# Deformable convolution with batch norm and SiLU, then branched spectral sequence mixing

A Trainium2 kernel in raw Bass, and a series of changes to it. Each change is traced through the code, then its result is given.

The kernel handles two pairs of images in `NQ` = 8 blocks of 256 pixels, and each block has two rounds `r = 2 * q + p`. Pool gathers corner rows from DRAM tables into `G`. The vector engine weighs them into `V`, the tensor engine transposes them into `val_ps` and `tail_ps`, the scalar engine copies them to `vT`, and the tensor engine convolves them. The vector engine then applies the SiLU, adds the residual into `x_tok` and normalises into `u_tok`, `u_hi` and `u_lo`. In each of 8 passes the tensor engine filters these blocks with 16 filters and accumulates the mixed products, the lag terms and the residual in `acc_ps`, and in all but the last it also hosts the next block's rounds. Counting semaphores between the engines order every buffer, several of them preloaded with `START` = 2.

## The inputs

The reference program's inputs, by name, type and shape:

~~~text
x: float32 [4, 64, 32, 32]
L0_conv_offset_w: float32 [18, 64, 3, 3]
L0_conv_offset_b: float32 [18]
L0_conv_mask_w: float32 [9, 64, 3, 3]
L0_conv_mask_b: float32 [9]
L0_conv_weight: float32 [64, 64, 3, 3]
L0_conv_bn_gamma: float32 [64]
L0_conv_bn_beta: float32 [64]
L0_conv_bn_mean: float32 [64]
L0_conv_bn_var: float32 [64]
L0_ffn_sigma: float32 [16]
L0_ffn_phi: float32 [2048, 16]
L0_ffn_M_u: float32 [4, 3, 64, 64]
L0_ffn_M_phi_plus: float32 [4, 16, 64, 64]
L0_ffn_M_phi_minus: float32 [4, 16, 64, 64]
L0_ffn_log_weights: float32 [4]
L0_ffn_gumbel: float32 [4]
~~~

## The kernel

This version passes the check below. Parts that the changes do not touch are left out, as marked.

~~~python
import numpy as np
import concourse.bass as bass
from concourse import mybir
from contextlib import ExitStack
F32, F16, I32 = mybir.dt.float32, mybir.dt.float16, mybir.dt.int32
ALU, ACT, AX = mybir.AluOpType, mybir.ActivationFunctionType, mybir.AxisListType
P = 128
B, C, H, W = 4, 64, 32, 32
T = H * W
BP = B // 2
NJ = T // (2 * P)
NQ = BP * NJ
NR = 2 * NQ
BLK = 4
TAPS = 9
NOFF = 3 * TAPS
NCH = 32
ROW = 4 * C
SIDE = H + 1
PH, PW = H + 2, W + 2
K = 16
HALF = T // 2
BRANCHES = 4
HLEN = HALF + 2
HPAD = P + 2
HROW = HPAD + HALF + 2
START = 2
LN1_EPS, LN2_EPS, BN_EPS = 1e-6, 1e-5, 1e-5
U_SCALE = 32.0
PHI_SCALE = 256.0
SEGS = [(0, HALF // 8), (HALF // 8, HALF // 4), (HALF // 4, HALF // 2), (HALF // 2, HALF)]
RSQRT_SEED = float(0x5F3759DF)
TAP_HALVES = (range(0, 5), range(5, 9))
NCOL = P + 1
WARM_UP = 9
HOSTED_AT = ((3, 4, 5, 10), (11, 12, 13, 15))
def metaformer_kernel(nc, x, offset_w, offset_b, mask_w, mask_b, weight, gamma, beta, mean, var,
                      sigma, phi, m_u, m_plus, m_minus, log_weights, gumbel, ident_in, grid_in, first_row_in, out):
    ctx = ExitStack()
    with ctx:
        def sb(name, shape, dt=F32):
            return ctx.enter_context(nc.sbuf_tensor(name, shape, dt))
        def sem(name):
            return ctx.enter_context(nc.semaphore(name))
        def dram(name, shape, dt=F32):
            return nc.dram_tensor(name, shape, dt, kind="Internal").ap()
        def ap(a, offset, dims):
            return bass.AP(a.tensor, offset, dims)
        padded = dram("padded", [B, PH, PW, C])
        table = [dram(f"corner_table{i}", [2 * SIDE * SIDE, ROW]) for i in range(BP)]
# ... lines 51 to 63 left out
        bn_row = sb("bn_row", [P, 4, C])
        x_tok = sb("x_tok", [P, NQ, 2, 2, C])
        stat = sb("stat", [P, 6, 16])
        offs = sb("offs", [P, NQ, BLK, NOFF])
        mask = sb("mask", [P, NQ, BLK, TAPS])
        pos = sb("pos", [P, BLK, TAPS, 2])
        pos_i = sb("pos_i", [P, BLK, TAPS, 2], I32)
        corner = sb("corner", [P, BLK, TAPS, 2])
        frac = sb("frac", [P, BLK, TAPS, 2])
        anti = sb("anti", [P, BLK, TAPS, 2])
        my = sb("my", [P, 2, BLK, TAPS])
        idx_f = sb("idx_f", [P, BLK, TAPS])
        idx = sb("idx", [P, 2, BLK, TAPS], I32)
        G = sb("G", [P, BLK, TAPS, ROW])
        V = sb("V", [P, 2, TAPS * C])
        vT = sb("vT", [P, 2, 5, P])
        y_chan = sb("y_chan", [P, P])
        expo = sb("expo", [P, 2, C])
        sil = sb("sil", [P, 2, C])
        cen = sb("cen", [P, 2, C])
        sq = sb("sq", [P, 2, C])
        st2 = sb("st2", [P, 6, 2])
        u_tok = sb("u_tok", [P, 2 * C])
        u_hi = sb("u_hi", [P, NQ, 2, 2, C], F16)
        u_lo = sb("u_lo", [P, NQ, 2, 2, C], F16)
# ... lines 89 to 107 left out
        w_raw = filt[0:C, late + 7432:late + 8008]
        x_ch = mixw_flat[:, 0:BP * T].rearrange("c (b t) -> c b t", b=BP)
        x_rev = mixw_flat[:, BP * T:2 * BP * T].rearrange("c (b t) -> c b t", b=BP)
        w_off_dup = mixw_flat[0:NOFF, 4096:5248].rearrange("o (t h c) -> o t h c", t=TAPS, h=2)
        w_off_raw = mixw_flat[0:NOFF, 5248:5824]
        f_rows = mixw_flat[0:K, 5824:5824 + 2 * HROW].bitcast(F16).rearrange("k (p h c) -> k p h c", p=2, h=2)
        phi_sb = mixw_flat[:, 7112:7240].rearrange("s (j p k) -> s j p k", j=NJ, p=2)
        n_uT = sb("n_uT", [P, 2 * BP * (1 + HALF)])
        n_tok = n_uT[:, 0:NQ * 4 * C].rearrange("s (q b p c) -> s q b p c", q=NQ, b=2, p=2)
        uT = n_uT[:].rearrange("c (p b a) -> c p b a", p=2, b=BP)
        bank = [ctx.enter_context(nc.psum_tensor(f"bank{i}", [P, 512], F32)) for i in range(8)]
        conv_ps, acc_ps = bank[0:2], bank[2:4]
        val_ps, tail_ps = bank[4:6], bank[6]
        off_bank = (bank[7], bank[4])
        scale_ps = bank[5]
        wts = bank[7][:, 0:2 * BLK * TAPS * 4].rearrange("s (z k t n) -> s z k t n", z=2, k=BLK, t=TAPS)
        tok_ps = [a[:, 256:256 + P] for a in acc_ps]
        y_ps, y_chan_ps = tail_ps[:, 256:256 + 2 * C], tail_ps[:, 384:384 + P]
        s_x = [sem(f"s_x{i}") for i in range(BP)]
        s_ident, s_const, s_woff, s_w, s_bn, s_phi, s_mats, s_small = (
            sem(n) for n in ("s_ident", "s_const", "s_woff", "s_w", "s_bn", "s_phi", "s_mats", "s_small"))
        ones_ready = sem("ones_ready")
        zeroed, border_stored, padded_stored = sem("zeroed"), sem("border_stored"), [sem(f"padded_stored{i}") for i in range(BP)]
        table_stored = [sem(f"table_stored{i}") for i in range(BP)]
        x_reversed = sem("x_reversed")
        x_turned, x_copied, n_ready, n_turned, n_copied = (
# ... lines 134 to 157 left out
        N_SMALL = 3
        N_MATS = 5 * BRANCHES
        block = ctx.enter_context(nc.Block())
        def load_matrices(engine, i, m):
            for r in range(BRANCHES):
                for kh in range(2):
                    engine.dma_start(m_raw[C * kh:C * kh + C, r, i, :].rearrange("d (k e) -> d k e", k=8),
                                     ap(m, (r * K + 8 * kh) * C * C, [[C, C], [C * C, 8], [1, C]])).then_inc(s_mats, 16)
        @block.sync
        def _(sp):
            sp.dma_start(ident_swap[:], ident_in).then_inc(s_ident, 16)
            for bp in range(BP):
                sp.dma_start(x_ch[:, bp, :], ap(x, bp * 2 * C * T, [[T, P], [1, T]])).then_inc(s_x[bp], 16)
            sp.dma_start(w_off_raw[0:2 * TAPS, :], ap(offset_w, 0, [[C * TAPS, 2 * TAPS], [1, C * TAPS]])).then_inc(s_woff, 16)
            sp.dma_start(w_off_raw[2 * TAPS:NOFF, :], ap(mask_w, 0, [[C * TAPS, TAPS], [1, C * TAPS]])).then_inc(s_woff, 16)
            sp.dma_start(grid[:], grid_in).then_inc(s_const, 16)
            sp.dma_start(first_row[:], first_row_in).then_inc(s_const, 16)
            sp.dma_start(off_bias[:, 0:2 * TAPS], ap(offset_b, 0, [[0, P], [1, 2 * TAPS]])).then_inc(s_const, 16)
            sp.dma_start(off_bias[:, 2 * TAPS:NOFF], ap(mask_b, 0, [[0, P], [1, TAPS]])).then_inc(s_const, 16)
            sp.dma_start(phi_sb, ap(phi, 0, [[2 * K, P], [2 * P * K, NJ], [1, 2 * K]]).rearrange("s j (p k) -> s j p k", p=2)
                         ).then_inc(s_phi, 16)
# ... lines 179 to 202 left out
            def load_filters(ks):
                for k in ks:
                    sp.dma_start(filt_h[:, k].rearrange("s p h c -> s (p h) c"),
                                 ap(hankel, k * 4 * HROW + HPAD - 2 - (P - 1), [[1, P], [HROW, 4], [1, HLEN]])
                                 ).then_inc(filt_loaded[k], 16)
# ... lines 208 to 214 left out
            sp.wait_ge(mats_summed, 4 * BRANCHES)
            sp.wait_ge(off_turned, BP)
            sp.wait_ge(w_ready, 2)
            load_filters(range(8, K))
        @block.gpsimd
        def _(pool):
# ... lines 221 to 223 left out
            for bp in range(BP):
                pool.wait_ge(table_stored[bp], 16 * 4)
                for q in range(4 * bp, 4 * bp + 4):
                    pool.wait_ge(idx_ready, q + 1)
                    for k in range(BLK):
                        pool.wait_ge(v_ready[k % 2], START + 2 * q + k // 2 - 1)
                        pool.sem_inc(pool_marks, 1)
                        for tap in range(TAPS):
# ... lines 232 to 236 left out
        def _(dve):
            steps = [0]
            def link(ins):
                steps[0] += 1
                ins.then_inc(dve_step, 1)
                dve.wait_ge(dve_step, steps[0])
            def rsqrt(y, v, t):
                link(dve.tensor_scalar(t.bitcast(I32), v.bitcast(I32), 1, None, ALU.logical_shift_right))
                link(dve.tensor_scalar(y.bitcast(I32), t.bitcast(I32), -1.0, RSQRT_SEED, ALU.mult, ALU.add))
                for _ in range(3):
                    link(dve.scalar_tensor_tensor(t, y, -0.5, y, ALU.mult, ALU.mult))
                    link(dve.tensor_tensor(t, t, v, ALU.mult))
                    link(dve.scalar_tensor_tensor(y, t, 1.5, y, ALU.add, ALU.mult))
            for s in (*v_ready, y_used):
                dve.sem_inc(s, START)
            dve.memset(ones[:], 1.0).then_inc(ones_ready, 1)
            dve.memset(f_rows, 0.0)
            for bp in range(BP):
                dve.wait_ge(s_x[bp], 16)
                dve.tensor_copy(x_rev[:, bp, :], x_ch[:, bp, ::-1]).then_inc(x_reversed, 1)
            dve.wait_ge(s_woff, 32)
            raw = w_off_raw.rearrange("o (c t) -> o t c", t=TAPS)
            dve.tensor_copy(w_off_dup[:, :, 0, :], raw)
            dve.tensor_copy(w_off_dup[:, :, 1, :], raw).then_inc(woff_ready, 1)
            def normalise_pixels(bp):
                qs = slice(4 * bp, 4 * bp + 4)
                xs = x_tok[:, qs].rearrange("s q p b c -> s (q p b) c")
                ns = n_tok[:, qs, :, ::-1].rearrange("s q b p c -> s q p b c")
                tmp = V[:].rearrange("s b n -> s (b n)")[:, 0:16 * C].rearrange("s (g c) -> s g c", c=C)
                cent = vT[:].rearrange("s b m n -> s (b m n)")[:, 0:16 * C].rearrange("s (g c) -> s g c", c=C)
                dve.wait_ge(x_copied, 2 * (bp + 1))
                link(dve.tensor_reduce(stat[:, 0, :], xs, AX.X, ALU.add))
                link(dve.tensor_scalar(stat[:, 1, :], stat[:, 0, :], 1.0 / C, None, ALU.mult))
                link(dve.tensor_tensor(cent, xs, stat[:, 1, :].unsqueeze(2).broadcast_to([P, 16, C]), ALU.subtract))
                link(dve.tensor_tensor(tmp, cent, cent, ALU.mult))
                link(dve.tensor_reduce(stat[:, 2, :], tmp, AX.X, ALU.add))
                link(dve.tensor_scalar(stat[:, 3, :], stat[:, 2, :], 1.0 / C, LN1_EPS, ALU.mult, ALU.add))
                rsqrt(stat[:, 4, :], stat[:, 3, :], stat[:, 5, :])
                c5 = cent.rearrange("s (q p b) c -> s q p b c", q=4, p=2)
                r5 = stat[:, 4, :].rearrange("s (q p b) -> s q p b", q=4, p=2)
                for p in range(2):
                    last = dve.tensor_tensor(n_tok[:, qs, :, 1 - p, :], c5[:, :, p], r5[:, :, p].unsqueeze(3).broadcast_to([P, 4, 2, C]), ALU.mult)
                last.then_inc(n_ready, 1)
            def offsets(bp):
                dve.wait_ge(off_turned, bp + 1)
                for b2 in range(2):
                    dst = offs[:, 4 * bp:4 * bp + 4, b2::2, :].rearrange("s (g j) p n -> s g (j p) n", g=2)
                    src = off_bank[bp][:, 256 * b2:256 * b2 + 256].rearrange("s (m g n) -> s g m n", m=4, g=2)
                    last = dve.tensor_tensor(dst, grid[:].rearrange("s (g m) n -> s g m n", g=2), src[:, :, :, 0:NOFF], ALU.subtract)
                last.then_inc(off_copied, 1)
                dve.wait_ge(off_copied, bp + 1)
            def masks(bp):
                m = mask[:, 4 * bp:4 * bp + 4].rearrange("s q k t -> s (q k t)")
                dve.wait_ge(mask_exp, bp + 1)
                link(dve.tensor_scalar(m, m, 1.0, None, ALU.add))
                link(dve.reciprocal(m, m))
# ... lines 293 to 314 left out
            def branch_logits():
                dve.wait_ge(s_small, 16 * N_SMALL)
                link(dve.tensor_tensor(br[:, 2, :], br[:, 0, :], br[:, 1, :], ALU.add))
                link(dve.tensor_reduce(br[:, 3, 0:1], br[:, 2, :], AX.X, ALU.max))
                dve.tensor_scalar(br[:, 4, :], br[:, 2, :], br[:, 3, 0:1], None, ALU.subtract).then_inc(br_ready, 1)
                for r in range(BRANCHES):
                    dve.memset(br[:, 8, r:r + 1], float(BRANCHES - r))
# ... lines 322 to 342 left out
            def spectrum_scales():
                rsqrt(sig[:, 1, :], sig[:, 0, :], sig[:, 2, :])
                link(dve.tensor_tensor(sig[:, 1, :], sig[:, 1, :], sig[:, 0, :], ALU.mult))
                rsqrt(sig[:, 3, :], sig[:, 1, :], sig[:, 2, :])
                link(dve.tensor_tensor(sig[:, 3, :], sig[:, 3, :], sig[:, 1, :], ALU.mult))
# ... lines 348 to 363 left out
            def filter_rows():
# ... lines 365 to 376 left out
                link(dve.reciprocal(f_max[:, 2:3], f_max[:, 1:2]))
                dve.tensor_scalar(f_diag[:], ident[0:K, 0:K], f_max[:, 2:3], None, ALU.mult).then_inc(diag_ready, 1)
            def weigh(q, p, b2):
                k = 2 * p + b2
                dve.wait_ge(gathered[k], 16 * TAPS * (q + 1))
                g = G[:, k].rearrange("s t (n c) -> s (t n) c", c=C)
                w = wts[:, q % 2, k].rearrange("s t n -> s (t n)").unsqueeze(2).broadcast_to([P, 4 * TAPS, C])
                link(dve.tensor_tensor(g, g, w, ALU.mult))
                link(dve.tensor_tensor(G[:, k, :, 0:2 * C], G[:, k, :, 0:2 * C], G[:, k, :, 2 * C:4 * C], ALU.add))
                if b2 == 0:
                    dve.wait_ge(val_turned, START + 2 * q + p)
                dve.tensor_tensor(V[:, b2].rearrange("s (t c) -> s t c", c=C), G[:, k, :, 0:C], G[:, k, :, C:2 * C], ALU.add
                                  ).then_inc(v_ready[b2], 1)
            def activate(q, p):
                r = 2 * q + p
                x2 = x_tok[:, q, p]
                dve.wait_ge(y_exp, r + 1)
                link(dve.tensor_scalar(expo[:], expo[:], 1.0, None, ALU.add))
                link(dve.reciprocal(sil[:], expo[:]))
                dve.tensor_tensor(sil[:], y_ps.rearrange("s (b c) -> s b c", b=2), sil[:], ALU.mult).then_inc(y_used, 1)
                dve.wait_ge(y_used, START + r + 1)
                link(dve.tensor_tensor(x2, x2, sil[:], ALU.add))
            def normalise(q, p):
# ... lines 400 to 409 left out
                rsqrt(st2[:, 4, :], st2[:, 3, :], st2[:, 5, :])
                dve.wait_ge(u_turned, START + r)
                link(dve.tensor_tensor(u, cen[:],
                                       st2[:, 4, :].unsqueeze(2).broadcast_to([P, 2, C]), ALU.mult))
                link(dve.tensor_scalar(hi, u, U_SCALE, None, ALU.mult))
                dve.scalar_tensor_tensor(lo, u, U_SCALE, hi, ALU.mult, ALU.subtract).then_inc(u_ready, 1)
            def finish(q, p):
                activate(q, p)
                normalise(q, p)
# ... lines 419 to 427 left out
            normalise_pixels(1)
            dve.wait_ge(n_ready, BP)
            dve.memset(vT[C:C + 1, :, 4, :], 1.0).then_inc(ones_ready, 1)
            main_weights()
            weigh(0, 0, 0)
            offsets(1)
            positions(1)
            weigh(0, 0, 1)
            dve.wait_ge(n_turned, 4)
            dve.wait_ge(padded_stored[1], 16 * 2 * NJ)
            dve.memset(uT[:, :, :, 0:1], 0.0).then_inc(uT_zeroed, 1)
            dve.wait_ge(f_scale_ready, 1)
            dve.scalar_tensor_tensor(f_scale[:], scale_ps[:, 0:K], 1.0 / U_SCALE, sig[:, 3, :], ALU.mult, ALU.mult
                                     ).then_inc(f_scale_done, 1)
            weigh(0, 1, 0)
            finish(0, 0)
            weigh(0, 1, 1)
            masks(1)
            weigh(1, 0, 0)
            finish(0, 1)
            weigh(1, 0, 1)
            for q in range(1, NQ):
                if q + 1 < NQ:
                    positions(q + 1)
                weigh(q, 1, 0)
                finish(q, 0)
                weigh(q, 1, 1)
# ... lines 455 to 460 left out
        def _(act):
            for i, v in enumerate((sigma, log_weights, gumbel)):
                dst = sig[:, 0, :] if i == 0 else br[:, i - 1, :]
                act.dma_start(dst, ap(v, 0, [[0, P], [1, K if i == 0 else BRANCHES]])).then_inc(s_small, 16)
            act.dma_start(w_raw, ap(weight, 0, [[C * TAPS, C], [1, C * TAPS]])).then_inc(s_w, 16)
            for i, v in enumerate((gamma, var)):
                act.dma_start(bn_col[:, i:i + 1], ap(v, 0, [[1, C], [1, 1]])).then_inc(s_bn, 16)
            for i, v in enumerate((gamma, beta, mean, var)):
                act.dma_start(bn_row[C:C + 1, i, :], ap(v, 0, [[C, 1], [1, C]])).then_inc(s_bn, 16)
            for s in (u_copied, *conv_copied):
                act.sem_inc(s, START)
            act.wait_ge(ones_ready, 1)
            act.activation(f_max[:, 0:1], ones[:, 0:1], ACT.Exp)
            for g in range(4):
                bp, jj = divmod(g, 2)
                act.wait_ge(x_turned, g + 1)
                act.copy(x_tok[:, 4 * bp + 2 * jj:4 * bp + 2 * jj + 2].rearrange("s q p b c -> s (q p b c)"),
                         bank[g][:]).then_inc(x_copied, 1)
            act.wait_ge(woff_turned, 1)
            act.wait_ge(zeroed, 2)
            act.copy(w_off[:, :, 0:NOFF], bank[6][:, 0:TAPS * NOFF].rearrange("c (t n) -> c t n", t=TAPS)).then_inc(woff_copied, 1)
            load_matrices(act, 1, m_minus)
            for r in range(BRANCHES):
                act.dma_start(mu_raw[:, r, :].rearrange("d (i e) -> d i e", i=3),
                              ap(m_u, r * 3 * C * C, [[C, C], [C * C, 3], [1, C]])).then_inc(s_mats, 16)
            def lay_out_normalised(bp):
                for jj in range(2):
                    act.wait_ge(n_turned, 2 * bp + jj + 1)
                    for p in range(2):
                        last = act.copy(n_pad[:, bp, 17 - 16 * jj:33 - 16 * jj, 2 - p:2 - p + W - 1:2],
                                        bank[2 + jj][:, 256 * p:256 * p + 256].rearrange("c (y x) -> c y x", x=16))
                    last.then_inc(n_copied, 1)
            def lay_out_offsets(bp):
                act.wait_ge(off_done, bp + 1)
                if bp:
                    act.wait_ge(off_turned, bp)
                act.copy(off_ch[:, 0, :], bank[0][:])
                act.copy(off_ch[:, 1, :], bank[1][:]).then_inc(off_laid, 1)
            def exp_masks(bp):
                act.wait_ge(off_copied, bp + 1)
                qs = slice(4 * bp, 4 * bp + 4)
                act.activation(mask[:, qs].rearrange("s q k t -> s (q k) t"),
                               offs[:, qs].rearrange("s q k n -> s (q k) n")[:, :, 2 * TAPS:NOFF], ACT.Exp).then_inc(mask_exp, 1)
# ... lines 504 to 509 left out
            for r in range(BRANCHES):
                for b in range(4):
                    act.wait_ge(mats_summed, 4 * r + b + 1)
                    act.copy(mixw[:, 3 - r, b // 2, 512 * (b % 2):512 * (b % 2) + 512], bank[b][:]).then_inc(mats_ready, 1)
                act.wait_ge(mu_summed, r + 1)
                act.copy(mu[:, 3 - r].rearrange("d i e -> d (i e)"), bank[6][:, 0:3 * C]).then_inc(mu_ready, 1)
            lay_out_normalised(1)
            lay_out_offsets(1)
            act.wait_ge(w_turned, 1)
            act.copy(w_main[:, 0:4, :], bank[6][:, 0:4 * C].rearrange("k (t o) -> k t o", t=4))
            act.copy(w_main[0:C, 4, :], bank[6][0:C, 4 * C:5 * C]).then_inc(w_copied, 1)
            def copy_values(r):
                act.wait_ge(val_turned, START + r + 1)
                for b2 in range(2):
                    act.copy(vT[:, b2, 0:4, :], val_ps[b2][:].rearrange("k (m s) -> k m s", m=4))
                act.copy(vT[0:C, :, 4, :], tail_ps[0:C, 0:256].rearrange("k (b s) -> k b s", b=2)).then_inc(val_copied, 1)
            def copy_convolved(r):
                act.wait_ge(y_convolved, r + 1)
                act.copy(y_chan[:], y_chan_ps).then_inc(y_copied, 1)
            def exp_y(r):
                act.wait_ge(y_done, r + 1)
                act.wait_ge(y_used, START + r)
                act.activation(expo[:], y_ps.rearrange("s (b c) -> s b c", b=2), ACT.Exp, scale=-1.0).then_inc(y_exp, 1)
            def copy_tokens(r):
                q, p = divmod(r, 2)
                act.wait_ge(u_turned, START + r + 1)
                act.copy(uT[:, p, q // NJ, 1 + P * (q % NJ):1 + P * (q % NJ) + P],
                         tok_ps[q % 2]).then_inc(u_copied, 1)
            copy_values(0)
            copy_convolved(0)
            exp_y(0)
            exp_masks(1)
            act.wait_ge(uT_zeroed, 1)
            copy_tokens(0)
            copy_values(1)
            copy_convolved(1)
            exp_y(1)
            copy_tokens(1)
            act.wait_ge(f_scale_done, 1)
            def copy_products(n, k):
                for b2 in range(2):
                    act.wait_ge(conv_done[b2], K * n + k + 1)
                    if n % NJ == 0:
                        act.activation(u_conv[:, k % 2, b2], conv_ps[b2][:, 0:2 * P].rearrange("c (p a) -> c p a", p=2), ACT.Copy,
                                       scale=f_scale[:, k:k + 1]).then_inc(conv_copied[b2], 1)
                        continue
                    for src in range(2):
                        half = slice(C * src, C * src + C)
                        c = conv_ps[b2][half, :]
                        first, stride = ((1, NCOL), (NCOL, 1 - NCOL))[src]
                        c = bass.AP(c.tensor, c.offset + first, [c.ap[0], [stride, 2], [1, P]])
                        last = act.activation(u_conv[half, k % 2, b2], c, ACT.Copy, scale=f_scale[half, k:k + 1])
                    last.then_inc(conv_copied[b2], 1)
            for n in range(NQ):
                for k in range(K):
                    copy_products(n, k)
                    if n == NQ - 1:
                        continue
                    for p, (values_at, y_at, turn_at, tokens_at) in enumerate(HOSTED_AT):
                        r = 2 * n + 2 + p
                        if k == values_at:
                            copy_values(r)
                        if k == y_at:
                            copy_convolved(r)
                        if k == turn_at:
                            exp_y(r)
                        if k == tokens_at:
                            copy_tokens(r)
                act.wait_ge(pass_mixed, n + 1)
                if n >= 2:
                    act.wait_ge(out_stored[n % 2], 16 * (n // 2))
                act.copy(o_sb[:, n % 2, :].rearrange("e (a p) -> e p a", p=2),
                         acc_ps[n % 2][:, 0:2 * P].rearrange("e (p a) -> e p a", p=2)).then_inc(out_copied, 1)
                act.wait_ge(out_copied, n + 1)
                act.dma_start(ap(out, (n // NJ) * 2 * C * T + 2 * P * (n % NJ), [[T, P], [1, 2 * P]]),
                              o_sb[:, n % 2, :]).then_inc(out_stored[n % 2], 16)
            for stored in out_stored:
                act.wait_ge(stored, 16 * NQ // 2)
        @block.tensor
        def _(pe):
            for s in (val_turned, u_turned):
# ... lines 591 to 611 left out
            def keep_warm(n):
                for _ in range(n):
                    pe.matmul(bank[6][:, 0:3 * P], ident, ident_swap[:].rearrange("s m c -> s (m c)"), start=True, stop=True)
            def turn_normalised(bp):
                pe.wait_ge(n_ready, bp + 1)
                pe.wait_ge(x_copied, 4)
                if bp:
                    pe.wait_ge(mats_ready, 4 * BRANCHES)
                for jj in range(2):
                    for j2 in range(2):
                        for p in range(2):
                            for b2 in range(2):
                                last = pe.matmul(bank[2 + jj][C * b2:C * b2 + C, 256 * p + P * (1 - j2):256 * p + P * (1 - j2) + P],
                                                 n_tok[:, 4 * bp + 2 * jj + j2, b2, 1 - p, :], ident, start=True, stop=True)
                    last.then_inc(n_turned, 1)
            def convolve_offsets(bp):
# ... lines 628 to 631 left out
                for t in range(len(TAP_HALVES[0])):
                    for b2 in range(2):
                        for tg in range(2):
# ... lines 635 to 638 left out
                            for jj in range(2):
# ... lines 640 to 643 left out
                                group = NCH * (2 * tg + jj)
                                last = pe.matmul(bank[b2][group:group + NCH, :], w_off[half, tap, :], a,
                                                 start=(t == 0), stop=(tap == TAP_HALVES[tg][-1]))
                last.then_inc(off_done, 1)
            def turn_offsets(bp):
                pe.wait_ge(off_laid, bp + 1)
                if bp:
                    pe.wait_ge(off_copied, bp)
                for b2 in range(2):
                    for j2 in range(2):
                        for p in range(2):
                            col = 64 * (4 * b2 + 2 * j2 + p)
                            src = 256 * (1 - p) + P * (1 - j2)
                            last = pe.matmul(off_bank[bp][:, col:col + 64], off_ch[:, b2, src:src + P], fold, start=True, stop=True)
                last.then_inc(off_turned, 1)
            pe.wait_ge(woff_copied, 1)
            keep_warm(WARM_UP)
            turn_normalised(0)
            keep_warm(1)
            convolve_offsets(0)
# ... lines 664 to 666 left out
            for r in range(BRANCHES):
                for p in range(2):
                    for kh in range(2):
# ... lines 670 to 675 left out
                        pe.matmul(bank[b][:], w_diag[rows, r, 1 + p, :], m_raw[rows, r, 1],
                                  start=False, stop=(r == BRANCHES - 1), skip_group_check=True).then_inc(mats_summed, 1)
                if r:
                    pe.wait_ge(mu_ready, r)
                pe.matmul(bank[6][:, 0:3 * C], w_diag[0:C, r, 0, :], mu_raw[:, r, :], start=(r == 0),
                          stop=(r == BRANCHES - 1), skip_group_check=True).then_inc(mu_summed, 1)
            turn_normalised(1)
            convolve_offsets(1)
            turn_offsets(1)
            pe.wait_ge(w_ready, 2)
            pe.wait_ge(mu_ready, BRANCHES)
            for m in range(5):
                rows = min(P, (TAPS - 2 * m) * C)
                last = pe.transpose(bank[6][0:rows, C * m:C * m + C], w_scaled[:, P * m:P * m + rows], ident[0:C, 0:C])
            last.then_inc(w_turned, 1)
            pe.wait_ge(diag_ready, 1)
            pe.matmul(scale_ps[:, 0:K], ones[:], f_diag[:], start=True, stop=True).then_inc(f_scale_ready, 1)
            def turn_values(r):
                for b2 in range(2):
                    pe.wait_ge(v_ready[b2], START + r + 1)
                pe.wait_ge(y_used, START + r)
                for b2 in range(2):
                    for m in range(4):
                        pe.transpose(val_ps[b2][:, P * m:P * m + P], V[:, b2, P * m:P * m + P], ident)
                    last = pe.transpose(tail_ps[0:C, P * b2:P * b2 + P], V[:, b2, 4 * P:4 * P + C], ident)
                last.then_inc(val_turned, 1)
            def convolve_values(r):
                pe.wait_ge(val_copied, r + 1)
                pe.sem_inc(pe_marks, 1)
                for m in range(5):
                    rows = min(P, (TAPS - 2 * m) * C + 1)
                    for b2 in range(2):
                        last = pe.matmul(y_chan_ps[C * b2:C * b2 + C, :], w_main[0:rows, m, :], vT[0:rows, b2, m, :],
                                         start=(m == 0), stop=(m == 4))
                last.then_inc(y_convolved, 1)
            def turn_convolved(r):
                pe.wait_ge(y_copied, r + 1)
                pe.transpose(y_ps, y_chan[:], ident).then_inc(y_done, 1)
            def turn_tokens(r):
                pe.wait_ge(u_ready, r + 1)
                pe.wait_ge(u_copied, START + r)
                pe.matmul(tok_ps[r // 2 % 2], u_tok[:], swap, start=True, stop=True).then_inc(u_turned, 1)
            pe.wait_ge(w_copied, 1)
            pe.wait_ge(ones_ready, 2)
            pe.wait_ge(f_scale_done, 1)
            for r in range(2):
                turn_values(r)
                convolve_values(r)
                turn_convolved(r)
                turn_tokens(r)
            for n in range(NQ):
                bp, j = divmod(n, NJ)
                seg0, nseg = unit_ranges(j)
                acc = acc_ps[n % 2]
                ranges = [(s, max(SEGS[s][0], P * j) - P * j, min(SEGS[s][1], P * j + P) - P * j)
                          for s in range(seg0, seg0 + nseg)]
                def convolve(k):
                    if n == 0:
                        pe.wait_ge(filt_loaded[k], 16)
                    for b2 in range(2):
                        pe.wait_ge(conv_copied[b2], START + K * n + k)
                        if j == 0:
                            for e, (u, part) in enumerate(((u_hi, 0), (u_hi, 1), (u_lo, 0))):
                                for src in range(2):
                                    h = filt_h[:, k, src, part, 2 - src:2 - src + P]
                                    h = bass.AP(h.tensor, h.offset, [h.ap[0], [(1, -1)[src] * 2 * HLEN + src, 2], [1, P]])
                                    last = pe.matmul(conv_ps[b2][C * src:C * src + C, 0:2 * P].rearrange("c (p a) -> c p a", p=2),
                                                     u[:, NJ * bp, b2, src], h, start=(e == 0), stop=(e == 2))
                            last.then_inc(conv_done[b2], 1)
                            continue
                        for j2 in range(j + 1):
                            c0 = 1 + P * (j - j2)
                            for e, (u, part) in enumerate(((u_hi, 0), (u_hi, 1), (u_lo, 0))):
                                h = filt_h[:, k, :, part, c0:c0 + NCOL]
                                last = pe.matmul(conv_ps[b2][:, 0:2 * NCOL].rearrange("c (t a) -> c t a", t=2),
                                                 u[:, NJ * bp + j2, b2].rearrange("s p c -> s (p c)"), h,
                                                 start=(j2 == 0 and e == 0), stop=(j2 == j and e == 2))
                        last.then_inc(conv_done[b2], 1)
                def mix(k):
                    for b2 in range(2):
                        pe.wait_ge(conv_copied[b2], START + K * n + k + 1)
                    pe.sem_inc(pe_marks, 1)
                    for s, a0, a1 in ranges:
                        for p in range(2):
                            for b2 in range(2):
                                last = pe.matmul(acc[C * b2:C * b2 + C, P * p + a0:P * p + a1], mixw[:, s, p, C * k:C * k + C],
                                                 u_conv[:, k % 2, b2, p, a0:a1], start=False, stop=False,
                                                 skip_group_check=True)
                    return last
                if n >= 2:
                    pe.wait_ge(out_copied, n - 1)
                pe.wait_ge(u_copied, START + 2 * n + 2)
                for p in range(2):
                    pe.matmul(acc[:, P * p:P * p + P], x_tok[:, n, p].rearrange("s b c -> s (b c)"), swap,
                              start=p == 0, stop=False, skip_group_check=True)
                for lag in range(3):
                    (src, shift), (src1, shift1) = [((p - lag) % 2, (p - lag) // 2) for p in range(2)]
                    for s, a0, a1 in ranges:
                        for b2 in range(2):
                            half = slice(C * b2, C * b2 + C)
                            u = uT[half, src, bp, 1 + P * j + shift + a0:1 + P * j + shift + a1]
                            u = bass.AP(u.tensor, u.offset, [u.ap[0], [(src1 - src) * BP * (1 + HALF) + shift1 - shift, 2], u.ap[-1]])
                            pe.matmul(acc[half, 0:2 * P].rearrange("e (p a) -> e p a", p=2)[:, :, a0:a1], mu[half, s, lag, :], u,
                                      start=False, stop=False, skip_group_check=True)
                for k in range(K):
                    convolve(k)
                    if k:
                        mix(k - 1)
                    if n == NQ - 1:
                        continue
                    for p, (values_at, y_at, turn_at, tokens_at) in enumerate(HOSTED_AT):
                        r = 2 * n + 2 + p
                        if k == values_at:
                            turn_values(r)
                        if k == y_at:
                            convolve_values(r)
                        if k == turn_at:
                            turn_convolved(r)
                        if k == tokens_at:
                            turn_tokens(r)
                mix(K - 1).then_inc(pass_mixed, 1)
def unit_ranges(j):
    hit = [s for s, (a, b) in enumerate(SEGS) if a < P * (j + 1) and b > P * j]
    return hit[0], len(hit)
_INS = ['x', 'L0_conv_offset_w', 'L0_conv_offset_b', 'L0_conv_mask_w', 'L0_conv_mask_b', 'L0_conv_weight',
        'L0_conv_bn_gamma', 'L0_conv_bn_beta', 'L0_conv_bn_mean', 'L0_conv_bn_var', 'L0_ffn_sigma', 'L0_ffn_phi',
        'L0_ffn_M_u', 'L0_ffn_M_phi_plus', 'L0_ffn_M_phi_minus', 'L0_ffn_log_weights', 'L0_ffn_gumbel']
def constants():
    s = P - 1 - np.arange(P)
    grid = np.zeros((P, 2 * NJ, NOFF), np.float32)
    for j in range(NJ):
        for p in range(2):
            for t in range(TAPS):
                grid[:, 2 * j + p, 2 * t] = H + 1 - (8 * j + s // 16 + t // 3)
                grid[:, 2 * j + p, 2 * t + 1] = W + 1 - (2 * (s % 16) + p + t % 3)
    first = np.array([k % 2 * SIDE * SIDE for k in range(BLK)], np.float32)
    return {"ident": np.stack([np.eye(P), np.eye(P)[::-1], np.tile(np.eye(C), (2, 2))], 1).astype(np.float32), "grid": grid, "first_row": np.tile(first, (P, 1))}
def kernel(**inputs):
# ... lines 814 to 819 left out
    for name, a in [(n, inputs[n]) for n in _INS] + list(constants().items()):
        a = _np.ascontiguousarray(a)
        arrays[f"in_{name}_dram"] = a
        args.append(nc.dram_tensor(f"in_{name}_dram", a.shape, _mybir.dt.from_np(a.dtype), kind="ExternalInput").ap())
    args.append(nc.dram_tensor("out_0_dram", (B, C, H, W), _mybir.dt.float32, kind="ExternalOutput").ap())
# ... lines 825 to 828 left out
~~~

## The check

Each version is built for the chip and then run in the instruction-level simulator with its race detector on. The run must end, and the outputs must be finite and agree with the reference within bounds. A version can fail by a data race (a PSUM bank conflict among them), a semaphore race, a deadlock, NaN or inf, wrong values, a read of memory that it has not written, or a refusal by the build. The simulator fills memory that was never written with NaN and refuses most reads of bytes that still belong to an earlier tile.

## Change 1, to the kernel above

~~~diff
--- before.py
+++ after.py
@@ -74,6 +74,7 @@
         my = sb("my", [P, 2, BLK, TAPS])
         idx_f = sb("idx_f", [P, BLK, TAPS])
         idx = sb("idx", [P, 2, BLK, TAPS], I32)
+        wts = sb("wts", [P, 2, BLK, TAPS, 4])
         G = sb("G", [P, BLK, TAPS, ROW])
         V = sb("V", [P, 2, TAPS * C])
         vT = sb("vT", [P, 2, 5, P])
@@ -117,11 +118,8 @@
         uT = n_uT[:].rearrange("c (p b a) -> c p b a", p=2, b=BP)
         bank = [ctx.enter_context(nc.psum_tensor(f"bank{i}", [P, 512], F32)) for i in range(8)]
         conv_ps, acc_ps = bank[0:2], bank[2:4]
-        val_ps, tail_ps = bank[4:6], bank[6]
-        off_bank = (bank[7], bank[4])
-        scale_ps = bank[5]
-        wts = bank[7][:, 0:2 * BLK * TAPS * 4].rearrange("s (z k t n) -> s z k t n", z=2, k=BLK, t=TAPS)
-        tok_ps = [a[:, 256:256 + P] for a in acc_ps]
+        val_ps, tail_ps, off_ps = bank[4:6], bank[6], bank[7]
+        tok_ps = off_ps
         y_ps, y_chan_ps = tail_ps[:, 256:256 + 2 * C], tail_ps[:, 384:384 + P]
         s_x = [sem(f"s_x{i}") for i in range(BP)]
         s_ident, s_const, s_woff, s_w, s_bn, s_phi, s_mats, s_small = (
@@ -281,7 +279,7 @@
                 dve.wait_ge(off_turned, bp + 1)
                 for b2 in range(2):
                     dst = offs[:, 4 * bp:4 * bp + 4, b2::2, :].rearrange("s (g j) p n -> s g (j p) n", g=2)
-                    src = off_bank[bp][:, 256 * b2:256 * b2 + 256].rearrange("s (m g n) -> s g m n", m=4, g=2)
+                    src = off_ps[:, 256 * b2:256 * b2 + 256].rearrange("s (m g n) -> s g m n", m=4, g=2)
                     last = dve.tensor_tensor(dst, grid[:].rearrange("s (g m) n -> s g m n", g=2), src[:, :, :, 0:NOFF], ALU.subtract)
                 last.then_inc(off_copied, 1)
                 dve.wait_ge(off_copied, bp + 1)
@@ -437,7 +435,7 @@
             dve.wait_ge(padded_stored[1], 16 * 2 * NJ)
             dve.memset(uT[:, :, :, 0:1], 0.0).then_inc(uT_zeroed, 1)
             dve.wait_ge(f_scale_ready, 1)
-            dve.scalar_tensor_tensor(f_scale[:], scale_ps[:, 0:K], 1.0 / U_SCALE, sig[:, 3, :], ALU.mult, ALU.mult
+            dve.scalar_tensor_tensor(f_scale[:], off_ps[:, 0:K], 1.0 / U_SCALE, sig[:, 3, :], ALU.mult, ALU.mult
                                      ).then_inc(f_scale_done, 1)
             weigh(0, 1, 0)
             finish(0, 0)
@@ -534,7 +532,7 @@
                 q, p = divmod(r, 2)
                 act.wait_ge(u_turned, START + r + 1)
                 act.copy(uT[:, p, q // NJ, 1 + P * (q % NJ):1 + P * (q % NJ) + P],
-                         tok_ps[q % 2]).then_inc(u_copied, 1)
+                         tok_ps[:, 0:P]).then_inc(u_copied, 1)
             copy_values(0)
             copy_convolved(0)
             exp_y(0)
@@ -654,7 +652,7 @@
                         for p in range(2):
                             col = 64 * (4 * b2 + 2 * j2 + p)
                             src = 256 * (1 - p) + P * (1 - j2)
-                            last = pe.matmul(off_bank[bp][:, col:col + 64], off_ch[:, b2, src:src + P], fold, start=True, stop=True)
+                            last = pe.matmul(off_ps[:, col:col + 64], off_ch[:, b2, src:src + P], fold, start=True, stop=True)
                 last.then_inc(off_turned, 1)
             pe.wait_ge(woff_copied, 1)
             keep_warm(WARM_UP)
@@ -689,7 +687,8 @@
                 last = pe.transpose(bank[6][0:rows, C * m:C * m + C], w_scaled[:, P * m:P * m + rows], ident[0:C, 0:C])
             last.then_inc(w_turned, 1)
             pe.wait_ge(diag_ready, 1)
-            pe.matmul(scale_ps[:, 0:K], ones[:], f_diag[:], start=True, stop=True).then_inc(f_scale_ready, 1)
+            pe.wait_ge(off_copied, BP)
+            pe.matmul(off_ps[:, 0:K], ones[:], f_diag[:], start=True, stop=True).then_inc(f_scale_ready, 1)
             def turn_values(r):
                 for b2 in range(2):
                     pe.wait_ge(v_ready[b2], START + r + 1)
@@ -714,7 +713,7 @@
             def turn_tokens(r):
                 pe.wait_ge(u_ready, r + 1)
                 pe.wait_ge(u_copied, START + r)
-                pe.matmul(tok_ps[r // 2 % 2], u_tok[:], swap, start=True, stop=True).then_inc(u_turned, 1)
+                pe.matmul(tok_ps[:, 0:P], u_tok[:], swap, start=True, stop=True).then_inc(u_turned, 1)
             pe.wait_ge(w_copied, 1)
             pe.wait_ge(ones_ready, 2)
             pe.wait_ge(f_scale_done, 1)
~~~

The change moves `wts` from a view of `bank[7]` to its own SBUF tensor and places the offset, filter-scale and token results all in `bank[7]` as `off_ps`, with one added wait on `off_copied`. Two things are to be checked: whether each new writer of `off_ps` starts only after the previous contents were read, and whether SBUF has room for `wts` beside the other tensors.

`turn_offsets(1)` waits `off_copied` at 1, which `offsets(0)` adds on its last read. The scale matmul waits on the added `pe.wait_ge(off_copied, BP)`, a count of 2. `offsets(1)` supplies it, and on the vector engine that call stands before `dve.wait_ge(f_scale_ready, 1)`, so no circle forms. The first `turn_tokens` follows `pe.wait_ge(f_scale_done, 1)`, counted on the read of `off_ps[:, 0:K]`. After that `turn_tokens(r)` waits `u_copied` at 2 + r: 2 from `act.sem_inc(s, START)` and one from each of the r earlier `copy_tokens`. Every writer therefore starts after the last reader.

`wts` takes 2 × 4 × 9 × 4 × 4 = 1,152 bytes per partition. The SBUF page of the Trainium skill puts usable space near 208 KiB, 212,992 bytes. The printed `sb` lines with `wts` sum to 83,632. By their indexing `filt_h` adds 65,792, `mixw` 32,768, and `u_conv`, `mu`, `w_diag` and `o_sb` 15,360. That is 197,552, leaving about 15,300 bytes for the smaller tensors; staging such as `w_raw` reuses `filt`.

Verdict: it passes the check.

Result: the version passed the check.

## Change 2, to the kernel above

~~~diff
--- before.py
+++ after.py
@@ -33,7 +33,8 @@
 TAP_HALVES = (range(0, 5), range(5, 9))
 NCOL = P + 1
 WARM_UP = 9
-HOSTED_AT = ((3, 4, 5, 10), (11, 12, 13, 15))
+HOSTED_AT = ((3, 4, 5), (11, 12, 13))
+TOKENS_AT, LAGS_AT = 10, 3
 def metaformer_kernel(nc, x, offset_w, offset_b, mask_w, mask_b, weight, gamma, beta, mean, var,
                       sigma, phi, m_u, m_plus, m_minus, log_weights, gumbel, ident_in, grid_in, first_row_in, out):
     ctx = ExitStack()
@@ -544,7 +545,6 @@
             copy_values(1)
             copy_convolved(1)
             exp_y(1)
-            copy_tokens(1)
             act.wait_ge(f_scale_done, 1)
             def copy_products(n, k):
                 for b2 in range(2):
@@ -563,9 +563,11 @@
             for n in range(NQ):
                 for k in range(K):
                     copy_products(n, k)
+                    if k == 0:
+                        copy_tokens(2 * n + 1)
                     if n == NQ - 1:
                         continue
-                    for p, (values_at, y_at, turn_at, tokens_at) in enumerate(HOSTED_AT):
+                    for p, (values_at, y_at, turn_at) in enumerate(HOSTED_AT):
                         r = 2 * n + 2 + p
                         if k == values_at:
                             copy_values(r)
@@ -573,8 +575,8 @@
                             copy_convolved(r)
                         if k == turn_at:
                             exp_y(r)
-                        if k == tokens_at:
-                            copy_tokens(r)
+                    if k == TOKENS_AT:
+                        copy_tokens(2 * n + 2)
                 act.wait_ge(pass_mixed, n + 1)
                 if n >= 2:
                     act.wait_ge(out_stored[n % 2], 16 * (n // 2))
@@ -722,7 +724,8 @@
                 turn_values(r)
                 convolve_values(r)
                 turn_convolved(r)
-                turn_tokens(r)
+                if r == 0:
+                    turn_tokens(r)
             for n in range(NQ):
                 bp, j = divmod(n, NJ)
                 seg0, nseg = unit_ranges(j)
@@ -735,6 +738,8 @@
                     for b2 in range(2):
                         pe.wait_ge(conv_copied[b2], START + K * n + k)
                         if j == 0:
+                            if k == 0 and b2 == 0:
+                                pe.wait_ge(u_ready, 2 * n + 2)
                             for e, (u, part) in enumerate(((u_hi, 0), (u_hi, 1), (u_lo, 0))):
                                 for src in range(2):
                                     h = filt_h[:, k, src, part, 2 - src:2 - src + P]
@@ -744,6 +749,8 @@
                             last.then_inc(conv_done[b2], 1)
                             continue
                         for j2 in range(j + 1):
+                            if k == 0 and b2 == 0 and j2 == j:
+                                pe.wait_ge(u_ready, 2 * n + 2)
                             c0 = 1 + P * (j - j2)
                             for e, (u, part) in enumerate(((u_hi, 0), (u_hi, 1), (u_lo, 0))):
                                 h = filt_h[:, k, :, part, c0:c0 + NCOL]
@@ -764,26 +771,33 @@
                     return last
                 if n >= 2:
                     pe.wait_ge(out_copied, n - 1)
-                pe.wait_ge(u_copied, START + 2 * n + 2)
-                for p in range(2):
-                    pe.matmul(acc[:, P * p:P * p + P], x_tok[:, n, p].rearrange("s b c -> s (b c)"), swap,
-                              start=p == 0, stop=False, skip_group_check=True)
-                for lag in range(3):
-                    (src, shift), (src1, shift1) = [((p - lag) % 2, (p - lag) // 2) for p in range(2)]
-                    for s, a0, a1 in ranges:
-                        for b2 in range(2):
-                            half = slice(C * b2, C * b2 + C)
-                            u = uT[half, src, bp, 1 + P * j + shift + a0:1 + P * j + shift + a1]
-                            u = bass.AP(u.tensor, u.offset, [u.ap[0], [(src1 - src) * BP * (1 + HALF) + shift1 - shift, 2], u.ap[-1]])
-                            pe.matmul(acc[half, 0:2 * P].rearrange("e (p a) -> e p a", p=2)[:, :, a0:a1], mu[half, s, lag, :], u,
-                                      start=False, stop=False, skip_group_check=True)
+                def add_lags():
+                    pe.wait_ge(u_copied, START + 2 * n + 2)
+                    pe.matmul(acc[:, P:2 * P], x_tok[:, n, 1].rearrange("s b c -> s (b c)"), swap,
+                              start=False, stop=False, skip_group_check=True)
+                    for lag in range(3):
+                        (src, shift), (src1, shift1) = [((p - lag) % 2, (p - lag) // 2) for p in range(2)]
+                        for s, a0, a1 in ranges:
+                            for b2 in range(2):
+                                half = slice(C * b2, C * b2 + C)
+                                u = uT[half, src, bp, 1 + P * j + shift + a0:1 + P * j + shift + a1]
+                                u = bass.AP(u.tensor, u.offset, [u.ap[0], [(src1 - src) * BP * (1 + HALF) + shift1 - shift, 2], u.ap[-1]])
+                                pe.matmul(acc[half, 0:2 * P].rearrange("e (p a) -> e p a", p=2)[:, :, a0:a1], mu[half, s, lag, :], u,
+                                          start=False, stop=False, skip_group_check=True)
+                pe.wait_ge(u_ready, 2 * n + 1)
+                pe.matmul(acc[:, 0:P], x_tok[:, n, 0].rearrange("s b c -> s (b c)"), swap,
+                          start=True, stop=False, skip_group_check=True)
                 for k in range(K):
                     convolve(k)
+                    if k == 0:
+                        turn_tokens(2 * n + 1)
                     if k:
                         mix(k - 1)
+                    if k == LAGS_AT:
+                        add_lags()
                     if n == NQ - 1:
                         continue
-                    for p, (values_at, y_at, turn_at, tokens_at) in enumerate(HOSTED_AT):
+                    for p, (values_at, y_at, turn_at) in enumerate(HOSTED_AT):
                         r = 2 * n + 2 + p
                         if k == values_at:
                             turn_values(r)
@@ -791,8 +805,8 @@
                             convolve_values(r)
                         if k == turn_at:
                             turn_convolved(r)
-                        if k == tokens_at:
-                            turn_tokens(r)
+                    if k == TOKENS_AT:
+                        turn_tokens(2 * n + 2)
                 mix(K - 1).then_inc(pass_mixed, 1)
 def unit_ranges(j):
     hit = [s for s, (a, b) in enumerate(SEGS) if a < P * (j + 1) and b > P * j]
~~~

The change moves the odd rounds' `turn_tokens` and `copy_tokens` into each pass after `convolve(0)`, and defers the lag matmuls to `add_lags` at `LAGS_AT`. Two things are to be checked: whether `convolve(0)` reads `u_hi` and `u_lo` only after `u_ready` covers both parities, and whether the sum begun in `acc[:, 0:P]` is kept through the `turn_tokens(2 * n + 1)` matmul into `tok_ps`.

`normalise` increments `u_ready` once a round, on the write of `lo`, after `hi` was linked. Block n is therefore complete at 2n + 2. `convolve(0)` waits for that before its matmuls when `j == 0`, and at `j2 == j` otherwise; earlier blocks were awaited in earlier passes. The first place holds.

In pass 0 `acc` is `acc_ps[0]`, `bank[2]`. `turn_tokens(1)` writes `tok_ps[1 // 2 % 2]`, which is columns 256 to 383 of that same bank, with `start=True`. By the PSUM page of the Trainium skill this clears the written-bits of the whole bank, so later `start=False` matmuls overwrite the residual in `acc[:, 0:P]`. That fault shows only in the output values; an access conflict comes first.

The scalar engine runs `copy_products(0, 0)`, then `copy_tokens(1)`, which reads `bank[2]`. `mix(0)` waits `conv_copied` at 3, met by `copy_products(0, 0)` alone; the `u_copied` wait stands in `add_lags` at `k` = 3. So `mix(0)` writes `bank[2]` unordered against that read. Disjoint columns do not help: one bank and quadrant admits one engine at a time.

Verdict: it fails with a data race.

Result: the version failed with a data race.

~~~text
PsumBankConflict: PSUM bank conflict (core 0): PE WRITE(bank2) and the earlier Activation READ(bank2) both use PSUM bank 2, partitions 0-31, and nothing orders them: the earlier instruction is Activation instruction #79 and engine PE is only synchronized with Activation instructions through #78. Two engines may not access one 2048-byte PSUM bank within the same 32-partition quadrant at the same time, reads included and whether or not their bytes overlap (here partitions 0-127 on Activation and 0-63 on PE): the bank is one single-ported RAM per partition and the hardware does not arbitrate. On trn2 the NEFF runs to completion and NRT reports TRAINIUM_NC_ERROR_TYPE_PSUM_COLLISION (NRT_EXEC_COMPLETED_WITH_ERR, code 1004), a colliding read can return corrupted data and a colliding Activation or DVE write is mostly dropped; measured for every pairing of a PE write, an Activation read or write and a DVE read or write in one block, clean across quadrants and across banks. Order the two with a semaphore wait, or put them on different banks. (neuron-cc's scheduler fences such pairs, in a pass concourse does not run; Tile serializes the accesses to each PSUM bank.)
[cut]
~~~

## Change 3, on top of change 1

~~~diff
--- before.py
+++ after.py
@@ -715,7 +715,6 @@
                 pe.wait_ge(u_copied, START + r)
                 pe.matmul(tok_ps[:, 0:P], u_tok[:], swap, start=True, stop=True).then_inc(u_turned, 1)
             pe.wait_ge(w_copied, 1)
-            pe.wait_ge(ones_ready, 2)
             pe.wait_ge(f_scale_done, 1)
             for r in range(2):
                 turn_values(r)
~~~

The change removes the tensor engine's wait for `ones_ready` to reach 2, leaving the waits on `w_copied` and `f_scale_done` before the first `turn_values`. Two things are to be checked: whether the memset of `vT[C:C + 1, :, 4, :]` is complete before `convolve_values(0)` reads that row, and whether `copy_values(0)` writes `vT` only after `normalise_pixels(1)` has finished with it as `cent`.

`dve.memset(vT[C:C + 1, :, 4, :], 1.0)` precedes `weigh(0, 0, 0)` in the vector engine's program. `weigh` adds to `v_ready[0]` on a later instruction of the same engine, whose increment covers the vector instructions before it, so the memset is complete before that increment. `turn_values(0)` waits `v_ready[b2]` at 3, which is 2 preloaded and one from `weigh`, and `convolve_values(0)` follows it on the tensor engine. The row is ready.

`normalise_pixels(1)` reads `cent` last in the two products that end with `n_ready`. `dve.wait_ge(n_ready, BP)` holds the vector engine until that count is 2, ahead of both first `weigh` calls. `copy_values(0)` waits `val_turned` at 3, which only `turn_values(0)` reaches, after those calls. The scratch use is over before `vT` is overwritten.

Verdict: it passes the check.

Result: the version passed the check.

## Change 4, on top of change 1

~~~diff
--- before.py
+++ after.py
@@ -434,6 +434,7 @@
             dve.wait_ge(n_turned, 4)
             dve.wait_ge(padded_stored[1], 16 * 2 * NJ)
             dve.memset(uT[:, :, :, 0:1], 0.0).then_inc(uT_zeroed, 1)
+            weigh(0, 1, 0)
             dve.wait_ge(f_scale_ready, 1)
             dve.scalar_tensor_tensor(f_scale[:], off_ps[:, 0:K], 1.0 / U_SCALE, sig[:, 3, :], ALU.mult, ALU.mult
                                      ).then_inc(f_scale_done, 1)
~~~

The change adds a call `weigh(0, 1, 0)` before the vector engine's wait on `f_scale_ready` and keeps the existing call after `f_scale_done`. Two things are to be checked: whether `G[:, 2]`, `V[:, 0]` and the count of `v_ready[0]` are right after both calls, and whether `val_turned` can reach the value that the added call awaits before `f_scale_done` is incremented.

`weigh` multiplies `G[:, 2]` in place, so the kept call would apply the weights a second time, to rows already summed. `v_ready[0]` would stand at 2 + 1 + 1 + 1 = 5 instead of 4, and the added call's 4 would already release Pool's gather for `q` = 1, `k` = 2 into the same slot. The first place is broken, but only once the added call completes.

The added call has `q` = 0, `p` = 1, `b2` = 0, so before writing `V` it runs `dve.wait_ge(val_turned, START + 2 * q + p)`, a count of 3. `val_turned` begins at 2, and its next increment is `turn_values(0)`. On the tensor engine that call stands after `pe.wait_ge(f_scale_done, 1)`.

`f_scale_done` is incremented only by the `dve.scalar_tensor_tensor` on `f_scale`, which now stands behind the added call. The vector engine waits for 3 with `val_turned` at 2, the tensor engine waits for 1 with `f_scale_done` at 0, and each holds what the other needs. The circle closes before the double weighting is reached.

Verdict: it deadlocks.

Result: the version deadlocked.

~~~text
DeadlockException: Deadlock detected!
simulate(): machine quiescent with 13 timeline(s) still parked — deadlock:
  Core 0: DVE waits for PE, PE waits for DVE.
  Core 0: DVE is stuck at I-1423 (TensorTensor, kernel.py:386): val_turned (Sem160) is 2 and must be >= 3. PE I-3849 (Matmult, kernel.py:700) would add 1, but comes 11 instructions after I-3838, where PE is stuck; 15 more instructions would add to it.
  Core 0: PE is stuck at I-3838 (EventSemaphore, just before kernel.py:699): f_scale_done (Sem134) is 0 and must be >= 1. DVE I-1425 (TensorScalarPtr, kernel.py:439) would add 1, but comes 1 instruction after I-1423, where DVE is stuck.
  Core 0: PL is stuck at I-3
~~~
